# A change to a kernel

A Trainium2 kernel in Tile for eight cores. Each change is traced through the code before it is run; then its result is given, and at the end why.

## The inputs

From the reference program:

~~~python
kernel_name = 'mk_adaln_d1_jaxref_r8_2b9be3'
~~~

The reference program's inputs, by name, type and shape, before any split over the cores:

~~~text
L0_attn_x: bfloat16 [8, 512, 128]
L0_attn_Wq: bfloat16 [128, 128]
L0_attn_bq: bfloat16 [128]
L0_attn_Wk: bfloat16 [128, 128]
L0_attn_bk: bfloat16 [128]
L0_attn_Wv: bfloat16 [128, 128]
L0_attn_bv: bfloat16 [128]
L0_attn_Wp: bfloat16 [128, 128]
L0_attn_bp: bfloat16 [128]
L0_ffn_shared_gate: bfloat16 [256, 128]
L0_ffn_shared_up: bfloat16 [256, 128]
L0_ffn_shared_down: bfloat16 [128, 256]
L0_ffn_gate_w: bfloat16 [8, 128, 256]
L0_ffn_up_w: bfloat16 [8, 128, 256]
L0_ffn_down_w: bfloat16 [8, 256, 128]
L0_ffn_router_w: bfloat16 [8, 128]
L0_ffn_routing_bias: bfloat16 [8]
L0_c: bfloat16 [8, 128]
L0_wmod: bfloat16 [128, 768]
~~~

## The kernel

This version passes the check below.

~~~python
import numpy as np
import ml_dtypes
import concourse.bass as bass
import concourse.tile as tile
from concourse import mybir
BF = mybir.dt.bfloat16
FH = mybir.dt.float16
F32 = mybir.dt.float32
ALU = mybir.AluOpType
ACTF = mybir.ActivationFunctionType
ET = mybir.EngineType
AX = mybir.AxisListType
NH = 16
DH = 8
NE = 8
EPS = 1e-5
NC_ = 4
BANKS = {"S": 3, "y": 1, "m": 1, "P": 4, "sl": 4, "sk": 99}
def input_shard_spec():
    b = ("core_a", "core_b", "hbm")
    return {"L0_attn_x": (b, None, None), "L0_c": (b, None)}
def _consts():
    ident = np.eye(128, dtype=np.float32)
    hm = (np.arange(128)[:, None] // DH == np.arange(NH)[None, :]).astype(np.float32)
    iota = np.broadcast_to(np.arange(NE, dtype=np.float32)[None, :], (128, NE))
    b = np.concatenate([ident, hm, iota], axis=1).astype(ml_dtypes.bfloat16)
    return np.concatenate([ident.astype(np.float16).view(np.uint16), b.view(np.uint16)], axis=1).view(ml_dtypes.bfloat16)
LAT = {"T": 190.0, "A": 190.0, "V": 140.0, "G": 80.0, "D": 1800.0}
SAME = {"T": 0.0, "A": 120.0, "V": 130.0, "G": 60.0, "D": 0.0}
LOOK = {"V": 400.0}
BOUND = 70.0
NWARM = 75
WSTEP = 107.0
XS = ("dma", "dma", "pe", "pe")
XE = ("V", "V", "V", "V")
HP_ = ("VGV", "VGV", "VVV", "VVV")
UM = ("VVV", "VVV", "AAA", "AAA")
SLACK = 60.0
class Buf:
    def __init__(self, tag, make):
        self.tag, self.make, self.users, self.t = tag, make, [], None
    def __getitem__(self, k):
        if self.t is None:
            self.t = self.make()
        return self.t[k]
class Plan:
    def __init__(self):
        self.ops = []
        self.lastw = {}
        self.readers = {}
    def op(self, e, dur, fn, r="", w="", p=0.0, bufs=(), at=0.0):
        o = dict(i=len(self.ops), w=w, e=e, dur=dur, fn=fn, p=p, bufs=list(bufs), at=at, deps=set())
        for n in r.split():
            assert n in self.lastw, n
            o["deps"].add(self.lastw[n])
            self.readers.setdefault(n, []).append(o["i"])
        for n in w.split():
            if n in self.lastw:
                o["deps"].add(self.lastw[n])
            o["deps"].update(x for x in self.readers.get(n, ()) if x != o["i"])
            self.lastw[n] = o["i"]
            self.readers[n] = []
        o["deps"].discard(o["i"])
        for b in o["bufs"]:
            b.users.append(o["i"])
        self.ops.append(o)
        return o
    def run(self, look=150.0):
        ops = self.ops
        n = len(ops)
        fin = [None] * n
        sta = [None] * n
        free = dict.fromkeys("TAVGD", 0.0)
        slots = {t: [0.0] * k for t, k in BANKS.items()}
        held = {}
        left = {}
        for o in ops:
            for b in o["bufs"]:
                left[id(b)] = len(b.users)
        todo = {e: [o for o in ops if o["e"] == e] for e in "TAVGD"}
        order = []
        def ready(o):
            t = o["at"]
            for d in o["deps"]:
                if fin[d] is None:
                    return None
                de = ops[d]["e"]
                t = max(t, fin[d] + (SAME[de] if de == o["e"] else LAT[de]))
            for b in o["bufs"]:
                if id(b) not in held:
                    if not slots[b.tag]:
                        return None
                    t = max(t, min(slots[b.tag]))
            return t
        while len(order) < n:
            best = None
            for e in "DTAVG":
                c = []
                for o in todo[e]:
                    t = ready(o)
                    if t is not None:
                        c.append((max(t, free[e]), o["p"], o["i"], o))
                if not c:
                    continue
                t0 = min(x[0] for x in c)
                c.sort(key=lambda z: (z[1], z[2]))
                x = next(z for z in c if z[0] <= t0 + look)
                if e in LOOK:
                    u = next((z for z in c if z[0] <= t0 + LOOK[e]), x)
                    if u[1] < -50000:
                        x = u
                for z in c:
                    if z[0] + (z[3]["dur"](z[0]) if callable(z[3]["dur"]) else z[3]["dur"]) <= x[0] + (SLACK if x[1] < -50000 else 0.0):
                        x = z
                        break
                if best is None or x[0] < best[0]:
                    best = x
            assert best is not None, "planner deadlock"
            t, _, _, o = best
            d = o["dur"](t) if callable(o["dur"]) else o["dur"]
            sta[o["i"]], fin[o["i"]] = t, t + d
            free[o["e"]] = t + d
            todo[o["e"]].remove(o)
            order.append(o)
            for b in o["bufs"]:
                if id(b) not in held:
                    s = min(slots[b.tag])
                    slots[b.tag].remove(s)
                    held[id(b)] = 0.0
                held[id(b)] = max(held[id(b)], t + d + LAT[o["e"]])
                left[id(b)] -= 1
                if left[id(b)] == 0:
                    slots[b.tag].append(held[id(b)])
        order.sort(key=lambda o: (sta[o["i"]], o["i"]))
        self.sta, self.fin = sta, fin
        return order
def mmc(n):
    return lambda t: n * (0.835 if t < 4930 else 0.425 if t < 8350 else 0.515)
def kernel(tc, ins, outs):
    nc = tc.nc
    out = outs[0]
    V, A, T, G, S = nc.vector, nc.scalar, nc.tensor, nc.gpsimd, nc.sync
    cst = nc.inline_tensor(_consts(), name="cst")
    pl = Plan()
    op = pl.op
    with (
        tc.sbuf_pool(name="w", bufs=1) as wp,
        tc.sbuf_pool(name="s", bufs=4) as sp,
        tc.sbuf_pool(name="pt", bufs=4) as pp,
        tc.tile_pool(name="dram", bufs=1, space=bass.MemoryType.DRAM) as dp,
        tc.psum_pool(name="ps", bufs=3) as ps,
        tc.psum_pool(name="ps1", bufs=1) as ps1,
    ):
        def sb(shape, dt, name):
            return wp.tile(shape, dt, name=name)
        x = sb([128, 4, 128], BF, "x")
        w4 = sb([128, 4, 128], BF, "w4")
        ct = sb([128, 1], BF, "ct")
        cs = sb([128, 280], BF, "cs")
        wmod = sb([128, 768], BF, "wmod")
        b4 = sb([128, 4], BF, "b4")
        bb = sb([128, 4], F32, "bb")
        rw = sb([8, 128], BF, "rw")
        rbb = sb([128, 8], BF, "rbb")
        gw = sb([128, 9, 256], BF, "gw")
        uw = sb([128, 9, 256], BF, "uw")
        dw = sb([128, 9, 2, 128], BF, "dw")
        sg = sb([128, 2, 128], BF, "sg")
        su = sb([128, 2, 128], BF, "su")
        sd = sb([128, 256], BF, "sd")
        mhalf = sb([128, 4], F32, "mhalf")
        eb = sb([128, 4], F32, "eb")
        onesh = sb([128, 128], FH, "onesh")
        vaug = sb([128, 4, NH, 9], FH, "vaug")
        identh = cs[:, 0:128].bitcast(FH)
        ident = cs[:, 128:256]
        hm = cs[:, 256:272]
        iota = cs[:, 272:280]
        every = [sb([128, 8, 128], BF, "every%d" % c) for c in range(NC_)]
        cc = []
        def ps_buf(tag, shape, dt, name):
            pool = ps if tag == "S" else ps1
            return Buf(tag, lambda: pool.tile(shape, dt, name=name, tag=tag))
        def load(eng, dst, src, name, at):
            op("D", 0.0, lambda: eng.dma_start(out=dst, in_=src), w=name, at=at, p=len(pl.ops))
        dmas = [
            (S, x[:], ins["L0_attn_x"][0].rearrange("(p j) c -> p j c", j=4), "x", 2230),
            (A, wmod[:], ins["L0_wmod"][:, :], "wmod", 3000),
            (S, ct[:], ins["L0_c"].rearrange("a k -> k a"), "ct", 3000),
            (A, cs[:], cst[:, :], "cs", 3350),
            (S, w4[:, 0], ins["L0_attn_Wq"][:, :], "wq", 3700),
            (S, w4[:, 1], ins["L0_attn_Wk"][:, :], "wk", 4050),
            (G, b4[:, 0:1], ins["L0_attn_bq"][:].unsqueeze(1), "bq", 3900),
            (G, b4[:, 1:2], ins["L0_attn_bk"][:].unsqueeze(1), "bk", 4050),
            (S, w4[:, 2], ins["L0_attn_Wv"][:, :], "wv", 4400),
            (S, w4[:, 3], ins["L0_attn_Wp"][:, :], "wp", 4800),
            (S, b4[:, 2:3], ins["L0_attn_bv"][:].unsqueeze(1), "bv", 5200),
            (S, b4[:, 3:4], ins["L0_attn_bp"][:].unsqueeze(1), "bp", 5600),
            (S, sg[:], ins["L0_ffn_shared_gate"].rearrange("(p i) h -> p i h", i=2), "sg", 6200),
            (S, su[:], ins["L0_ffn_shared_up"].rearrange("(p i) h -> p i h", i=2), "su", 6600),
            (S, sd[:], ins["L0_ffn_shared_down"][:, :], "sd", 7000),
            (S, rw[:], ins["L0_ffn_router_w"][:, :], "rw", 7400),
            (S, rbb[:], ins["L0_ffn_routing_bias"][:].partition_broadcast(128), "rbb", 7800),
            (S, gw[:, 0:8], ins["L0_ffn_gate_w"].rearrange("e h i -> h e i"), "gw", 9800),
            (S, uw[:, 0:8], ins["L0_ffn_up_w"].rearrange("e h i -> h e i"), "uw", 11400),
            (S, dw[:, 0:8], ins["L0_ffn_down_w"].rearrange("e (p i) h -> p e i h", i=2), "dw", 13000),
        ]
        for eng, dst, src, nm, at in dmas:
            eng.dma_start(out=dst, in_=src)
            op("D", 0.0, lambda: None, w=nm, at=at - 1800.0, p=-1e7)
        zz = sb([128, 128], BF, "zz")
        warm = ps_buf("y", [128, 128], F32, "warm")
        op("V", 40, lambda: V.memset(zz[:], 0.0), w="zz", at=300, p=-1e6)
        for i in range(NWARM):
            op("T", mmc(128), lambda: T.matmul(warm[:, 0:128], zz[:], zz[:], start=True, stop=True), r="zz", bufs=[warm], at=300 + WSTEP * i, p=1e9)
        P0 = -1000.0
        k_ = [P0]
        def nxt():
            k_[0] += 1
            return k_[0]
        e1 = sb([128, 1], F32, "e1")
        cT = sb([128, 2], BF, "cT")
        sw = sb([128, 4, 128], FH, "sw")
        al = sb([128, 4], F32, "al")
        wT = sb([128, 4, 128], FH, "wT")
        mod = sb([128, 6], F32, "mod")
        op("G", 31, lambda: G.memset(mhalf[:], -0.5), w="mhalf", at=2500, p=nxt())
        op("G", 31, lambda: G.memset(eb[:], float(np.exp(-1.0))), w="eb", at=2500, p=nxt())
        op("A", 94, lambda: A.activation(e1[:], ct[:], ACTF.Exp, scale=-1.0), r="ct", w="e1", p=nxt())
        st1 = sb([128, 4, 6], F32, "st1")
        mv1 = sb([128, 4, 2], F32, "mv1")
        rs1 = [sb([128, 2], F32, "rs1_%d" % g) for g in range(2)]
        for g in range(2):
            for j in (2 * g, 2 * g + 1):
                op("V", 202, lambda j=j: V.bn_stats(st1[:, j], x[:, j]), r="x", w="st1%d" % j, p=nxt())
            for j in (2 * g, 2 * g + 1):
                op("V", 75, lambda j=j: V.bn_aggr(mv1[:, j], st1[:, j]), r="st1%d" % j, w="mv1%d" % j, p=nxt())
            op("G", 175, lambda g=g: G.tensor_scalar(rs1[g][:], mv1[:, 2 * g : 2 * g + 2, 1], EPS, None, ALU.add), r="mv1%d mv1%d" % (2 * g, 2 * g + 1), w="rs1%d" % g, p=nxt())
            op("G", 664, lambda g=g: G.tensor_tensor(rs1[g][:], rs1[g][:], mhalf[:, 0:2], ALU.pow), r="mhalf", w="rs1%d" % g, p=nxt())
        op("V", 69, lambda: V.tensor_scalar(e1[:], e1[:], 1.0, None, ALU.add), w="e1", p=P0 - 10)
        op("V", 75, lambda: V.reciprocal(e1[:], e1[:]), w="e1", p=P0 - 9)
        op("V", 69, lambda: V.tensor_scalar(cT[:, 0:1], ct[:], e1[:], None, ALU.mult), r="ct e1", w="cT", p=P0 - 8)
        op("V", 69, lambda: V.scalar_tensor_tensor(cT[:, 1:2], ct[:], e1[:], cT[:, 0:1], ALU.mult, ALU.subtract), r="ct e1", w="cT", p=P0 - 7)
        for i, n_ in enumerate("qk"):
            op("A", 200, lambda i=i: A.activation(sw[:, i], w4[:, i], ACTF.Sign), r="w" + n_, w="sw" + n_, p=nxt())
        op("G", 125, lambda: G.tensor_copy(bb[:, 0:2], b4[:, 0:2]), r="bq bk", w="bbqk", p=nxt() + 1)
        op("V", 335, lambda: V.tensor_reduce(al[:, 0:2], w4[:, 0:2], AX.X, ALU.add, apply_absolute_value=True), r="wq wk", w="alqk", p=-900)
        op("V", 70, lambda: V.tensor_scalar(al[:, 0:2], al[:, 0:2], 1.0 / 128, None, ALU.mult), w="alqk", p=-900)
        wtp = ps_buf("S", [128, 4, 512], FH, "wtp")
        for i in range(2):
            op("T", mmc(128), lambda i=i: T.transpose(wtp[:, 0, i * 128 : (i + 1) * 128], sw[:, i], identh), r="sw%s cs" % "qk"[i], w="wtp%d" % i, bufs=[wtp], p=nxt())
        op("A", 264, lambda: A.copy(wT[:, 0:2].rearrange("p a b -> p (a b)"), wtp[:, 0, 0:256]), r="wtp0 wtp1", w="wTqk", bufs=[wtp], p=nxt())
        mps = ps_buf("S", [128, 2, 512], F32, "mps")
        def f_mps():
            for i in range(6):
                T.matmul(mps[:, 0, 2 * i : 2 * i + 2], wmod[:, i * 128 : (i + 1) * 128], cT[:], start=True, stop=True)
        op("T", 170, f_mps, r="cT wmod", w="mps", bufs=[mps], p=nxt())
        op("V", 77, lambda: V.tensor_reduce(mod[:], mps[:, 0, 0:12].rearrange("p (i z) -> p i z", z=2), AX.X, ALU.add), r="mps", w="mod", bufs=[mps], p=nxt())
        op("V", 70, lambda: V.tensor_scalar(mod[:, 1::3], mod[:, 1::3], 1.0, None, ALU.add), w="mod", p=nxt())
        op("A", 200, lambda: A.activation(sw[:, 2], w4[:, 2], ACTF.Sign), r="wv", w="swv", p=nxt())
        vtp = ps_buf("m", [128, 256], FH, "vtp")
        op("T", mmc(128), lambda: T.transpose(vtp[:, 0:128], sw[:, 2], identh), r="swv cs", w="vtp", bufs=[vtp], p=nxt())
        nm1 = sb([128, 1], F32, "nm1")
        op("V", 70, lambda: V.scalar_tensor_tensor(nm1[:], mv1[:, 3:4, 0], -1.0, rs1[1][:, 1:2], ALU.mult, ALU.mult), r="mv13 rs11", w="nm1", p=nxt())
        xn = [sb([128, 128], FH, "xn1_%d" % j) for j in range(4)]
        op("A", 387, lambda: A.activation(xn[3][:], x[:, 3], ACTF.Identity, scale=rs1[1][:, 1:2], bias=nm1[:]), r="x rs11 nm1", w="xn3", p=nxt())
        for j in range(3):
            op("V", 223, lambda j=j: V.tensor_scalar(xn[j][:], x[:, j], mv1[:, j, 0:1], rs1[j // 2][:, j % 2 : j % 2 + 1], ALU.subtract, ALU.mult),
               r="x mv1%d rs1%d" % (j, j // 2), w="xn%d" % j, p=nxt())
        op("A", 158, lambda: A.copy(wT[:, 2], vtp[:, 0:128]), r="vtp", w="wTv", bufs=[vtp], p=nxt() + 20)
        hTs = [sb([128, 256], FH, "hT%d" % i) for i in range(2)]
        tps = [ps_buf("S", [128, 2, 1024], FH, "tp1_%d" % i) for i in range(2)]
        def tpa(i):
            return tps[i][:, 0]
        for j in range(4):
            op("T", mmc(128), lambda j=j: T.transpose(tpa(j // 2)[:, (j % 2) * 128 : (j % 2) * 128 + 128], xn[j][:], identh),
               r="xn%d cs" % j, w="tp1%d" % j, bufs=[tps[j // 2]], p=nxt())
        op("V", 319, lambda: V.tensor_scalar(hTs[0][:], tpa(0)[:, 0:256], mod[:, 1:2], mod[:, 0:1], ALU.mult, ALU.add),
           r="tp10 tp11 mod", w="hT0", bufs=[tps[0]], p=nxt())
        op("A", 451, lambda: A.activation(hTs[1][:], tpa(1)[:, 0:256], ACTF.Identity, scale=mod[:, 1:2], bias=mod[:, 0:1]),
           r="tp12 tp13 mod", w="hT1", bufs=[tps[1]], p=nxt())
        q0 = sb([128, 128], FH, "q0")
        q1 = sb([128, 384], FH, "q1")
        ks = [sb([128, 256], FH, "k%d" % i) for i in range(2)]
        kp0 = ps_buf("S", [128, 2, 512], F32, "kp0")
        qp0 = ps_buf("S", [128, 2, 512], F32, "qp0")
        op("T", mmc(256), lambda: T.matmul(kp0[:, 0, 0:256], wT[:, 1], hTs[0][:], start=True, stop=True), r="wTqk hT0", w="kp0", bufs=[kp0], p=nxt())
        op("T", mmc(128), lambda: T.matmul(qp0[:, 0, 0:128], wT[:, 0], hTs[0][:, 0:128], start=True, stop=True), r="wTqk hT0", w="qp0", bufs=[qp0], p=nxt())
        op("A", 451, lambda: A.activation(ks[0][:], kp0[:, 0, 0:256], ACTF.Identity, scale=al[:, 1:2], bias=bb[:, 1:2]), r="kp0 alqk bbqk", w="k0", bufs=[kp0], p=nxt())
        op("V", 319, lambda: V.tensor_scalar(q0[:], qp0[:, 0, 0:128], al[:, 0:1], bb[:, 0:1], ALU.mult, ALU.add), r="qp0 alqk bbqk", w="q0", bufs=[qp0], p=nxt())
        kp1 = ps_buf("S", [128, 2, 512], F32, "kp1")
        qp1 = ps_buf("m", [128, 512], F32, "qp1")
        op("T", mmc(256), lambda: T.matmul(kp1[:, 0, 0:256], wT[:, 1], hTs[1][:], start=True, stop=True), r="wTqk hT1", w="kp1", bufs=[kp1], p=nxt())
        op("A", 451, lambda: A.activation(ks[1][:], kp1[:, 0, 0:256], ACTF.Identity, scale=al[:, 1:2], bias=bb[:, 1:2]), r="kp1 alqk bbqk", w="k1", bufs=[kp1], p=nxt())
        op("G", 283, lambda: G.memset(vaug[:, :, :, 8:9], 1.0), w="va0 va1", at=3000, p=nxt())
        op("G", 135, lambda: G.memset(onesh[:], 1.0), w="onesh", at=3000, p=nxt())
        vps = ps_buf("m", [128, 512], F32, "vps")
        def f_v(i):
            for s in (2 * i, 2 * i + 1):
                T.matmul(vps[:, s * 128 : (s + 1) * 128], hTs[s // 2][:, (s % 2) * 128 : (s % 2) * 128 + 128], wT[:, 2], start=True, stop=True)
        for i in range(2):
            op("T", mmc(256), lambda i=i: f_v(i), r="wTv hT%d" % i, w="vps%d" % i, bufs=[vps], p=500 + i)
        for i in range(2):
            op("V", 331, lambda i=i: V.tensor_copy(vaug[:, 2 * i : 2 * i + 2, :, 0:8], vps[:, i * 256 : (i + 1) * 256].rearrange("p (s h d) -> p s h d", s=2, h=NH)),
               r="vps0 vps1", w="va%d" % i, bufs=[vps], p=500 + i)
        def f_q1():
            T.matmul(qp1[:, 0:128], wT[:, 0], hTs[0][:, 128:256], start=True, stop=True)
            T.matmul(qp1[:, 128:384], wT[:, 0], hTs[1][:], start=True, stop=True)
        op("T", mmc(384), f_q1, r="wTqk hT0 hT1", w="qp1", bufs=[qp1], p=-100)
        op("V", 590, lambda: V.tensor_scalar(q1[:], qp1[:, 0:384], al[:, 0:1], bb[:, 0:1], ALU.mult, ALU.add), r="qp1 alqk bbqk", w="q1a q1b", bufs=[qp1], p=-440 + 45)
        qma = sb([128, NH, 128], FH, "qma")
        qmb = sb([128, NH, 384], FH, "qmb")
        for h in range(NH):
            op("V", 163, lambda h=h: V.tensor_scalar(qma[:, h], q0[:], hm[:, h : h + 1], None, ALU.mult), r="q0 cs", w="qa%d" % h, p=-450 + 10 * h if h < 4 else 10 * h)
        op("G", 2900, lambda: G.memset(qmb[:].bitcast(F32), 0.0), w=" ".join("qb%d" % h for h in range(NH)), at=2900, p=-600)
        for h in range(NH):
            op("D", 600, lambda h=h: S.dma_start(out=qmb[DH * h : DH * h + DH, h], in_=q1[DH * h : DH * h + DH, :]), r="q1a q1b", w="qb%d" % h, p=5000 + 10 * h)
        q2 = sb([128, 512], BF, "q2")
        k2 = sb([128, 512], BF, "k2")
        mx = sb([16, 2], F32, "mx")
        vb = sb([16, 1], F32, "vb")
        vbh = sb([16, 1], BF, "vbh")
        ones16 = sb([16, 128], BF, "ones16")
        unsafe = sb([128, 1], mybir.dt.int32, "unsafe")
        yfb = sb([128, 4, 128], FH, "yfb")
        FP = 6000.0
        op("G", 30, lambda: G.memset(ones16[:], 1.0), w="ones16", at=5000, p=FP)
        op("G", 240, lambda: G.memset(yfb[:].bitcast(F32), 0.0), w="yfb", at=5000, p=FP + 5)
        op("G", 380, lambda: G.tensor_tensor(q2[:, 0:128], q0[:], q0[:], ALU.mult), r="q0", w="q2a", p=FP)
        op("G", 1000, lambda: G.tensor_tensor(q2[:, 128:512], q1[:], q1[:], ALU.mult), r="q1a q1b", w="q2b", p=FP + 1)
        for i in range(2):
            op("G", 650, lambda i=i: G.tensor_tensor(k2[:, i * 256 : i * 256 + 256], ks[i][:], ks[i][:], ALU.mult), r="k%d" % i, w="k2%d" % i, p=FP)
        for i, (src, rr) in enumerate(((q2, "q2a q2b"), (k2, "k20 k21"))):
            nb = ps_buf("m", [128, 512], F32, "nb%d" % i)
            op("T", lambda t: 220 + mmc(512)(t), lambda src=src, nb=nb: T.matmul(nb[0:16, :], hm, src[:], start=True, stop=True), r="cs " + rr, w="nb%d" % i, bufs=[nb], p=FP)
            op("V", 602, lambda nb=nb, i=i: V.reduce_max(mx[:, i : i + 1], nb[0:16, :], AX.X), r="nb%d" % i, w="mx%d" % i, bufs=[nb], p=FP)
        op("V", 70, lambda: V.tensor_tensor(vb[:], mx[:, 0:1], mx[:, 1:2], ALU.mult), r="mx0 mx1", w="vb", p=FP)
        op("V", 70, lambda: V.tensor_scalar(vb[:], vb[:], 1.0 / (DH * BOUND * BOUND), None, ALU.mult), w="vb", p=FP)
        op("V", 70, lambda: V.tensor_tensor(vb[:], vb[:], vb[:], ALU.mult), w="vb", p=FP)
        op("V", 70, lambda: V.tensor_tensor(vbh[:], vb[:], vb[:], ALU.mult), r="vb", w="vbh", p=FP)
        nf = ps_buf("m", [128, 512], F32, "nf")
        op("T", 250, lambda: T.matmul(nf[:, 0:1], ones16[:], vbh[:], start=True, stop=True), r="ones16 vbh", w="nf", bufs=[nf], p=FP)
        ok = sb([128, 1], F32, "ok")
        op("V", 70, lambda: V.tensor_scalar(ok[:], nf[:, 0:1], 1.0, None, ALU.is_lt), r="nf", w="ok", bufs=[nf], p=FP)
        op("V", 70, lambda: V.tensor_scalar(unsafe[:], ok[:], -1.0, 1.0, ALU.mult, ALU.add), r="ok", w="unsafe", p=FP)
        def f_guard():
            rv = nc.values_load(unsafe[0:1, 0:1], min_val=0, max_val=1)
            with tc.If(rv > 0):
                for j in range(4):
                    with tc.For_i(0, NH) as h:
                        qh = sb([128, 128], FH, "fb_q%d" % j)
                        dd = sb([128, 512], F32, "fb_d%d" % j)
                        pt = sb([128, 512], FH, "fb_p%d" % j)
                        mr = sb([128, 2], F32, "fb_m%d" % j)
                        V.tensor_scalar(qh[:], q0[:] if j == 0 else q1[:, j * 128 - 128 : j * 128], hm[:, bass.ds(h, 1)], None, ALU.mult)
                        sp_ = ps1.tile([128, 512], F32, name="fb_s%d" % j, tag="m")
                        for i in range(2):
                            T.matmul(sp_[:, i * 256 : i * 256 + 256], qh[:], ks[i][:], start=True, stop=True)
                        V.reduce_max(mr[:, 0:1], sp_[:], AX.X)
                        V.tensor_scalar(dd[:], sp_[:], mr[:, 0:1], -(DH ** -0.5), ALU.subtract, ALU.mult)
                        G.tensor_tensor(dd[:], eb[:, 0:1].to_broadcast([128, 512]), dd[:], ALU.pow)
                        V.reduce_sum(mr[:, 1:2], dd[:], AX.X)
                        V.reciprocal(mr[:, 1:2], mr[:, 1:2])
                        V.tensor_scalar(pt[:], dd[:], mr[:, 1:2], None, ALU.mult)
                        tp_ = ps1.tile([128, 4, 256], FH, name="fb_t%d" % j, tag="m")
                        for i in range(4):
                            T.transpose(tp_[:, i, 0:128], pt[:, i * 128 : i * 128 + 128], identh)
                        p2 = sb([128, 4, 128], FH, "fb_pt%d" % j)
                        V.tensor_copy(p2[:], tp_[:, :, 0:128])
                        yp_ = ps1.tile([128, 512], F32, name="fb_y%d" % j, tag="m")
                        for i in range(4):
                            T.matmul(yp_[:, 0:8], p2[:, i], vaug[:, i, bass.ds(h, 1), 0:8].rearrange("p a d -> p (a d)"), start=(i == 0), stop=(i == 3))
                        V.tensor_copy(yfb[:, j, bass.ds(h * DH, DH)], yp_[:, 0:8])
        op("T", 500, lambda: None, r="unsafe", w="gT", p=FP)
        op("A", 100, lambda: None, r="unsafe", w="gA", p=FP)
        op("G", 500, lambda: None, r="unsafe", w="gG", p=FP)
        op("V", 500, f_guard, r="unsafe eb cs q0 q1a q1b k0 k1 va0 va1 gT gA gG", w="yfb", p=FP)
        LP = 1000.0
        gabp = sb([128, 2], F32, "gabp")
        dga = sb([128, 128], FH, "dga")
        dgb = sb([128, 128], FH, "dgb")
        s2 = sb([128, 2], F32, "s2")
        apg = sb([128, 1], F32, "apg")
        wpg = sb([128, 128], FH, "wpg")
        gbB = sb([128, 128], F32, "gbB")
        rwT = sb([128, 8], BF, "rwT")
        gg = mod[:, 2::3]
        op("V", 70, lambda: V.tensor_scalar(s2[:], gg, 0.0, 2.0, ALU.is_ge, ALU.mult), r="mod", w="s2", p=LP)
        gf = sb([128, 2], F32, "gf")
        op("V", 70, lambda: V.scalar_tensor_tensor(gf[:], gg, -1.0, gg, ALU.mult, ALU.max), r="mod", w="gf", p=LP)
        op("V", 70, lambda: V.tensor_scalar(gf[:], gf[:], 0.25, None, ALU.max), w="gf", p=LP)
        op("V", 70, lambda: V.scalar_tensor_tensor(gf[:], s2[:], -1.0, gf[:], ALU.add, ALU.mult), r="s2", w="gf", p=LP)
        op("V", 70, lambda: V.tensor_copy(bb[:, 2:4], b4[:, 2:4]), r="bv bp", w="bbvp", p=LP)
        op("V", 335, lambda: V.tensor_reduce(al[:, 2:4], w4[:, 2:4], AX.X, ALU.add, apply_absolute_value=True), r="wv wp", w="alvp", p=LP)
        op("V", 70, lambda: V.tensor_scalar(al[:, 2:4], al[:, 2:4], 1.0 / 128, None, ALU.mult), w="alvp", p=LP)
        op("V", 70, lambda: V.tensor_tensor(apg[:], al[:, 3:4], gf[:, 0:1], ALU.mult), r="alvp gf", w="apg", p=LP)
        op("A", 200, lambda: A.activation(sw[:, 3], w4[:, 3], ACTF.Sign), r="wp", w="swp", p=-600)
        op("V", 163, lambda: V.tensor_scalar(wpg[:], sw[:, 3], apg[:], None, ALU.mult), r="swp apg", w="wpg", p=LP)
        op("V", 70, lambda: V.tensor_tensor(gabp[:, 0:1], gf[:, 0:1], bb[:, 3:4], ALU.mult), r="gf bbvp", w="gabp0", p=LP)
        op("V", 70, lambda: V.tensor_copy(gabp[:, 1:2], gf[:, 1:2]), r="gf", w="gabp1", p=LP - 1)
        op("V", 163, lambda: V.tensor_scalar(dgb[:], identh, gabp[:, 1:2], None, ALU.mult), r="gabp1 cs", w="dgb", p=LP - 1)
        op("V", 163, lambda: V.tensor_scalar(dga[:], identh, gabp[:, 0:1], None, ALU.mult), r="gabp0 cs", w="dga", p=LP)
        t2 = ps_buf("m", [128, 128], F32, "t2")
        op("T", mmc(128), lambda: T.matmul(t2[:, 0:128], onesh[:], dgb[:], start=True, stop=True), r="onesh dgb", w="t2", bufs=[t2], p=LP - 1)
        op("V", 198, lambda: V.tensor_copy(gbB[:], t2[:, 0:128]), r="t2", w="gbB", bufs=[t2], p=LP)
        t3 = ps_buf("m", [128, 1024], BF, "t3")
        def f_t3(i):
            T.transpose(t3[:, i * 128 : (i + 1) * 128], sg[:, i], ident)
            T.transpose(t3[:, 256 + i * 128 : 256 + (i + 1) * 128], su[:, i], ident)
            T.transpose(t3[:, 512 + i * 128 : 512 + (i + 1) * 128], sd[:, i::2], ident)
            if i == 1:
                T.transpose(t3[:, 768:776], rw[:], ident[0:8, 0:8])
        for i in range(2):
            op("T", mmc(384 + 100 * i), lambda i=i: f_t3(i), r="sg su sd rw cs", w="t3", bufs=[t3], p=LP + 1)
        op("V", 198, lambda: V.tensor_copy(dw[:, 8].rearrange("p i h -> p (i h)"), t3[:, 512:768]), r="t3", w="dw8", bufs=[t3], p=LP + 2)
        op("V", 198, lambda: V.tensor_copy(gw[:, 8], t3[:, 0:256]), r="t3", w="gw8", bufs=[t3], p=LP + 3)
        op("V", 198, lambda: V.tensor_copy(uw[:, 8], t3[:, 256:512]), r="t3", w="uw8", bufs=[t3], p=LP + 3)
        op("V", 70, lambda: V.tensor_copy(rwT[:], t3[:, 768:776]), r="t3", w="rwT", bufs=[t3], p=LP + 3)
        t1 = ps_buf("m", [128, 256], FH, "t1")
        op("T", mmc(128), lambda: T.transpose(t1[:, 0:128], wpg[:], identh), r="wpg cs", w="t1", bufs=[t1], p=LP + 4)
        op("V", 192, lambda: V.tensor_scalar(wT[:, 3], t1[:, 0:128], al[:, 2:3], None, ALU.mult), r="t1 alvp", w="wTp", bufs=[t1], p=LP + 4)
        op("V", 192, lambda: V.scalar_tensor_tensor(dga[:], t1[:, 0:128], bb[:, 2:3], dga[:], ALU.mult, ALU.add), r="t1 bbvp", w="dga", bufs=[t1], p=LP + 4)
        for e in (8, 0, 1, 2, 3, 4, 5, 6, 7):
            op("G", 625, lambda e=e: G.tensor_tensor(dw[:, e], dw[:, e], gbB[:].unsqueeze(1).to_broadcast([128, 2, 128]), ALU.mult),
               r="gbB dw" if e < 8 else "gbB", w="dw8" if e == 8 else "dw_%d" % e, p=20000 + e)
        scale = DH ** -0.5
        HP = 4
        def attention(c, base):
            yb = ps_buf("y", [128, NH, 9], F32, "y%d" % c)
            for hg in range(NH // HP):
                for s2 in range(2):
                    t = hg * 2 + s2
                    p = base + 1000 * t
                    Sb = ps_buf("S", [128, 2, 512], F32, "S%d_%d" % (c, t))
                    Pb = Buf("P", lambda c=c: pp.tile([128, 2, HP, 128], BF, name="P"))
                    def f_s(Sb=Sb, hg=hg, s2=s2):
                        q_ = (qma if c == 0 else qmb)[:, HP * hg : HP * hg + HP]
                        if c:
                            q_ = q_[:, :, (c - 1) * 128 : c * 128]
                        for b in range(2):
                            T.matmul(Sb[:, b].rearrange("p (h t) -> p h t", h=HP), ks[s2][:, b * 128 : b * 128 + 128], q_, start=True, stop=True)
                    def f_e(Sb=Sb, Pb=Pb):
                        A.activation(Pb[:].rearrange("p a b c -> p (a b c)"), Sb[:].rearrange("p a b -> p (a b)"), ACTF.Exp, scale=scale)
                    def f_av(Pb=Pb, hg=hg, s2=s2):
                        for b in range(2):
                            for i in range(HP):
                                T.matmul(
                                    yb[:, HP * hg + i],
                                    Pb[:, b, i],
                                    vaug[:, 2 * s2 + b, HP * hg + i],
                                    start=(hg == 0 and s2 == 0 and b == 0 and i == 0),
                                    stop=(hg == NH // HP - 1 and s2 == 1 and b == 1 and i == HP - 1),
                                    skip_group_check=True,
                                )
                    qs_ = " ".join("q%s%d" % ("a" if c == 0 else "b", HP * hg + i) for i in range(HP))
                    tk = "%d_%d" % (c, t)
                    op("T", mmc(1024), f_s, r="k%d %s" % (s2, qs_), w="S" + tk, bufs=[Sb], p=p)
                    op("A", 904, f_e, r="S" + tk, w="P" + tk, bufs=[Sb, Pb], p=p)
                    op("T", 205, f_av, r="P%s va%d" % (tk, s2), w="y%d" % c, bufs=[Pb, yb], p=p + 500)
            return yb
        def post(c, yb, p):
            ys = sb([128, NH], F32, "ysum%d" % c)
            yn = sb([128, 128], FH, "yn%d" % c)
            C = str(c)
            mt = "y" if c == NC_ - 1 else "m"
            op("V", 170, lambda: V.reciprocal(ys[:], yb[:, :, 8]), r="y" + C, w="ys" + C, bufs=[yb], p=p)
            op("V", 202, lambda: V.tensor_tensor(yn[:].rearrange("p (h d) -> p h d", h=NH), yb[:, :, 0:8], ys[:].unsqueeze(2).to_broadcast([128, NH, 8]), ALU.mult),
               r="ys%s y%s" % (C, C), w="yn" + C, bufs=[yb], p=p)
            op("V", 190, lambda: V.copy_predicated(yn[:], unsafe[:].to_broadcast([128, 128]), yfb[:, c]), r="unsafe yfb", w="yn" + C, p=p)
            ytp = ps_buf(mt, [128, 256], FH, "ytp" + C)
            yT = sb([128, 128], FH, "yT" + C)
            op("T", mmc(128), lambda: T.transpose(ytp[:, 0:128], yn[:], identh), r="yn%s cs" % C, w="ytp" + C, bufs=[ytp], p=p)
            op("V", 131, lambda: V.tensor_copy(yT[:], ytp[:, 0:128]), r="ytp" + C, w="yT" + C, bufs=[ytp], p=p)
            pps = ps_buf(mt, [128, 128], F32, "pps" + C)
            def f_p():
                T.matmul(pps[:, 0:128], ident, x[:, c], start=True, stop=False)
                T.matmul(pps[:, 0:128], onesh[:], dga[:], start=False, stop=False)
                T.matmul(pps[:, 0:128], yT[:], wT[:, 3], start=False, stop=True)
            op("T", mmc(384), f_p, r="yT%s x onesh dga wTp cs" % C, w="pps" + C, bufs=[pps], p=p)
            x1 = sb([128, 128], F32, "x1_" + C)
            st = sb([128, 6], F32, "st2" + C)
            mv = sb([128, 2], F32, "mv2" + C)
            rs = sb([128, 1], F32, "rs2" + C)
            op("V", 198, lambda: V.bn_stats(st[:], pps[:, 0:128]), r="pps" + C, w="st" + C, bufs=[pps], p=p)
            op("V", 75, lambda: V.bn_aggr(mv[:], st[:]), r="st" + C, w="mv" + C, p=p)
            op("G", 70, lambda: G.tensor_scalar(rs[:], mv[:, 1:2], EPS, None, ALU.add), r="mv" + C, w="rs" + C, p=p)
            op("G", 505, lambda: G.tensor_tensor(rs[:], rs[:], mhalf[:, 0:1], ALU.pow), r="mhalf", w="rs" + C, p=p)
            x2 = sb([128, 128], FH, "x2_" + C)
            op("V", 319, lambda: V.tensor_scalar(x2[:], pps[:, 0:128], mv[:, 0:1], rs[:], ALU.subtract, ALU.mult), r="pps%s mv%s rs%s" % (C, C, C), w="x2" + C, bufs=[pps], p=p)
            op("V", 198, lambda: V.tensor_copy(x1[:], pps[:, 0:128]), r="pps" + C, w="x1" + C, bufs=[pps], p=p + 1)
            tp = ps_buf(mt, [128, 256], FH, "tp2" + C)
            h2 = sb([128, 128], FH, "h2T" + C)
            op("T", mmc(128), lambda: T.transpose(tp[:, 0:128], x2[:], identh), r="x2%s cs" % C, w="tp" + C, bufs=[tp], p=p)
            op("V", 252, lambda: V.tensor_scalar(h2[:], tp[:, 0:128], mod[:, 4:5], mod[:, 3:4], ALU.mult, ALU.add), r="tp%s mod" % C, w="h2" + C, bufs=[tp], p=p)
            lps = ps_buf(mt, [128, 128], F32, "lps" + C)
            op("T", 30, lambda: T.matmul(lps[:, 0:8], h2[:], rwT[:], start=True, stop=True), r="h2%s rwT" % C, w="lps" + C, bufs=[lps], p=p)
            lg = sb([128, 8], F32, "lg" + C)
            m8 = sb([128, 8], F32, "m8" + C)
            i8 = sb([128, 8], mybir.dt.uint32, "i8" + C)
            i2 = sb([128, 2], F32, "i2" + C)
            ex = sb([128, 2], F32, "ex" + C)
            sm = sb([128, 1], F32, "sm" + C)
            mn = sb([128, 2], F32, "mn" + C)
            w0 = sb([128, 8], FH, "w0" + C)
            w1 = sb([128, 8], FH, "w1" + C)
            op("V", 77, lambda: V.tensor_tensor(lg[:], lps[:, 0:8], rbb[:], ALU.add), r="lps%s rbb" % C, w="lg" + C, bufs=[lps], p=p)
            op("V", 77, lambda: V.max(m8[:], lg[:]), r="lg" + C, w="m8" + C, p=p)
            op("G", 670, lambda: G.tensor_tensor(ex[:], eb[:, 0:2], m8[:, 0:2], ALU.pow), r="eb m8" + C, w="ex" + C, p=p)
            op("V", 77, lambda: V.max_index(i8[:], m8[:], lg[:]), r="m8%s lg%s" % (C, C), w="i8" + C, p=p + 1)
            op("V", 70, lambda: V.tensor_copy(i2[:], i8[:, 0:2]), r="i8" + C, w="i2" + C, p=p + 1)
            op("V", 131, lambda: V.tensor_scalar(w0[:], iota, i2[:, 0:1], None, ALU.is_equal), r="cs i2" + C, w="w0" + C, p=p + 1)
            op("V", 131, lambda: V.tensor_scalar(w1[:], iota, i2[:, 1:2], None, ALU.is_equal), r="cs i2" + C, w="w1" + C, p=p + 1)
            op("V", 75, lambda: V.scalar_tensor_tensor(sm[:], ex[:, 0:1], 2.0, ex[:, 1:2], ALU.add, ALU.add), r="ex" + C, w="sm" + C, p=p)
            op("V", 75, lambda: V.reciprocal(sm[:], sm[:]), w="sm" + C, p=p)
            op("V", 75, lambda: V.scalar_tensor_tensor(mn[:], ex[:], 1.0, sm[:].to_broadcast([128, 2]), ALU.add, ALU.mult), r="ex%s sm%s" % (C, C), w="mn" + C, p=p)
            op("V", 131, lambda: V.tensor_scalar(w0[:], w0[:], mn[:, 1:2], None, ALU.mult), r="mn" + C, w="w0" + C, p=p)
            op("V", 138, lambda: V.scalar_tensor_tensor(w0[:], w1[:], mn[:, 0:1], w0[:], ALU.mult, ALU.add), r="mn%s w1%s" % (C, C), w="w0" + C, p=p)
            xs = sb([128, 8, 128], BF, "xs" + C)
            if XS[c] == "pe":
                bps = ps_buf("S", [128, 8, 128], F32, "bps" + C)
                def f_b(g):
                    for i in range(4):
                        e = g * 4 + i
                        T.matmul(bps[:, e], w0[:, e : e + 1].to_broadcast([128, 128]), identh, start=True, stop=True)
                for g in range(2):
                    op("T", mmc(512), lambda g=g: f_b(g), r="cs w0" + C, w="bps%s%d" % (C, g), bufs=[bps], p=p)
                for g in range(2):
                    op("V", 602, lambda g=g: V.tensor_tensor(xs[:, 4 * g : 4 * g + 4], bps[:, 4 * g : 4 * g + 4], h2[:].unsqueeze(1).to_broadcast([128, 4, 128]), ALU.mult),
                       r="bps%s%d h2%s" % (C, g, C), w="xs%s%d" % (C, g), bufs=[bps], p=p + g)
            else:
                wtb = ps_buf(mt, [128, 256], FH, "wtb" + C)
                wt = sb([8, 128], BF, "wt" + C)
                wB = sb([128, 8, 128], BF, "wB" + C)
                wd = dp.tile([8, 128], BF, name="wd" + C)
                op("T", 60, lambda: T.transpose(wtb[0:8, 0:128], w0[:], identh), r="cs w0" + C, w="wtb" + C, bufs=[wtb], p=p)
                op("V", 131, lambda: V.tensor_copy(wt[:], wtb[0:8, 0:128]), r="wtb" + C, w="wt" + C, bufs=[wtb], p=p)
                op("D", 600, lambda: S.dma_start(out=wd[:, :], in_=wt[:]), r="wt" + C, w="wd" + C, p=0)
                op("D", 1400, lambda: S.dma_start(out=wB[:], in_=wd[:, :].partition_broadcast(128)), r="wd" + C, w="wB" + C, p=0)
                for g in range(2):
                    if XE[c] == "V":
                        op("V", 335, lambda g=g: V.tensor_tensor(xs[:, 4 * g : 4 * g + 4], wB[:, 4 * g : 4 * g + 4], h2[:].unsqueeze(1).to_broadcast([128, 4, 128]), ALU.mult),
                           r="wB%s h2%s" % (C, C), w="xs%s%d" % (C, g), p=p + 3000 + g)
                    else:
                        ts = ["xs%s%d_%d" % (C, g, k) for k in range(2)]
                        for k in range(2):
                            e = 4 * g + 2 * k
                            op("G", 640, lambda e=e: G.tensor_tensor(xs[:, e : e + 2], wB[:, e : e + 2], h2[:].unsqueeze(1).to_broadcast([128, 2, 128]), ALU.mult),
                               r="wB%s h2%s" % (C, C), w=ts[k], p=p + 3000 + g)
                        op("D", 0, lambda: None, r=" ".join(ts), w="xs%s%d" % (C, g), at=-9e9, p=-1e9)
            return x1, h2, xs
        def ffn(c, x1, h2, xs, p):
            C = str(c)
            last = c == NC_ - 1
            groups = ((8,), (0, 1, 2, 3), (4, 5, 6, 7))
            hd = sb([128, 9, 2, 128], BF, "hd" + C)
            us = sb([128, 9, 2, 128], BF, "us" + C)
            fin = "P%d_7" % (NC_ - 1)
            o = 0
            hdt = []
            for u, es in enumerate(groups):
                m = len(es)
                w = m * 256
                pu = p + 20 * u
                tk = "%s%d" % (C, u)
                def f_mm(dst, wt, rhs, es=es):
                    for a, e in enumerate(es):
                        for i in range(2):
                            T.matmul(dst()[:, a, i], wt[:, 8, i * 128 : (i + 1) * 128] if e == 8 else wt[:, e, i::2], rhs(e), start=True, stop=True)
                def buf(nm, m=m, tk=tk):
                    return ps_buf("S", [128, 4, 2, 128], F32, nm + "p" + tk)
                def flat(a, m=m):
                    return a[:, 0:m].rearrange("p a i t -> p (a i t)")
                hsl = lambda t, o=o, m=m: t[:, o : o + m].rearrange("p a i t -> p (a i t)")
                o += m
                xr = "" if es[0] == 8 else "xs%s%d" % (C, u - 1)
                ub = buf("U")
                um = UM[c][u]
                op("T", mmc(w), lambda ub=ub, f_mm=f_mm: f_mm(lambda: ub[:], uw, lambda e: h2[:] if e == 8 else xs[:, e]),
                   r="h2%s uw uw8 %s%s" % (C, xr, " useq" if um == "V" else " " + fin), w="U" + tk, bufs=[ub], p=pu + (PU if um == "V" else 0))
                if um == "V":
                    op("V", 68 + 1.042 * w, lambda ub=ub, flat=flat, hsl=hsl: V.tensor_copy(hsl(us), flat(ub[:])), r="U" + tk, w="us%s useq" % tk, bufs=[ub], p=pu + PU)
                elif um == "A":
                    op("A", 52 + 0.833 * w, lambda ub=ub, flat=flat, hsl=hsl: A.copy(hsl(us), flat(ub[:])), r="U" + tk, w="us" + tk, bufs=[ub], p=pu + 1e6 + 10)
                gb = buf("G")
                if c < 2:
                    slt = sb([128, w], BF, "sl" + tk)
                    slb = Buf("sk", lambda slt=slt: slt)
                else:
                    slb = Buf("sl", lambda: sp.tile([128, 1024], BF, name="sl"))
                op("T", mmc(w), lambda gb=gb, f_mm=f_mm: f_mm(lambda: gb[:], gw, lambda e: h2[:]),
                   r="h2%s gw gw8 S%d_7" % (C, NC_ - 1), w="G" + tk, bufs=[gb], p=pu + 1e5)
                op("A", 52 + 0.833 * w, lambda gb=gb, w=w, slb=slb, flat=flat: A.activation(slb[:, 0:w], flat(gb[:]), ACTF.Silu),
                   r="G%s %s tl" % (tk, fin), w="sl" + tk, bufs=[gb, slb], p=pu + 1e6)
                pool = HP_[c][u] == "G"
                if pool:
                    hts = ["hd%s_%d" % (tk, e) for e in range(m)]
                else:
                    hts = ["hd" + tk]
                hdt.append(" ".join(hts))
                for e in range(m) if pool else ():
                    op("G", 640, lambda e=e, slb=slb, o=o, m=m: G.tensor_tensor(
                        hd[:, o - m + e].rearrange("p i t -> p (i t)"), us[:, o - m + e].rearrange("p i t -> p (i t)"), slb[:, e * 256 : e * 256 + 256], ALU.mult),
                       r="us%s sl%s" % (tk, tk), w="hd%s_%d" % (tk, e), bufs=[slb], p=pu)
                if not pool:
                    if um == "X":
                        op("V", 68 + 1.042 * w, lambda w=w, slb=slb, hsl=hsl, ub=ub, flat=flat: V.tensor_tensor(hsl(hd), flat(ub[:]), slb[:, 0:w], ALU.mult),
                           r="U%s sl%s" % (tk, tk), w="hd" + tk, bufs=[slb, ub], p=pu)
                    else:
                        op("V", 68 + 0.521 * w, lambda w=w, slb=slb, hsl=hsl: V.tensor_tensor(hsl(hd), hsl(us), slb[:, 0:w], ALU.mult),
                           r="us%s sl%s" % (tk, tk), w="hd" + tk, bufs=[slb], p=pu)
            acc = ps_buf("m", [128, 512], F32, "acc" + C)
            def f_d(u, es):
                q = 0 if u == 0 else 1 if u == 1 else 5
                for a, e in enumerate(es):
                    for i in range(2):
                        T.matmul(acc[:, 0:128], hd[:, q + a, i], dw[:, e, i], start=(e == 8 and i == 0), stop=(e == 7 and i == 1), skip_group_check=True)
            for u, es in enumerate(groups):
                dr = " ".join("dw8" if e == 8 else "dw_%d" % e for e in es)
                allhd = hdt[u] if last else " ".join(hdt)
                op("T", mmc(len(es) * 256), lambda u=u, es=es: f_d(u, es), r="%s %s" % (allhd, dr), w="acc" + C, bufs=[acc], p=p + 200)
            ob = sb([128, 128], BF, "ob" + C)
            op("V", 202, lambda: V.tensor_tensor(ob[:], acc[:, 0:128], x1[:], ALU.add), r="acc%s x1%s" % (C, C), w="ob" + C, bufs=[acc], p=p)
            def f_out():
                inc = cc[0].remote_dma_broadcast_einops(every[c][:], ob[:], remote_sem=cc[0].sems[c], repeat="R p f -> S p R f")
                cc[0].wait_inc(cc[0].sems[c], inc, acquire=[every[c][:]])
                S.dma_start(out=out.rearrange("b (p j) c -> p b j c", j=4)[:, :, c], in_=every[c][:])
            op("G", 300, f_out, r="ob" + C, w="out" + C, p=p)
        PU = 0.0
        op("D", 0, lambda: None, w="useq")
        PRI = {"att": lambda c: 8000.0 * c + 1000, "post": lambda c: -90000.0 + 100 * c, "ffn": lambda c: 500.0 + 8000 * c}
        ybs = [attention(c, PRI["att"](c)) for c in range(NC_)]
        op("A", 1283, lambda: None, r="P%d_7" % (NC_ - 1), w="tl", p=-1e6)
        for c in range(NC_):
            f = post(c, ybs[c], PRI["post"](c))
            ffn(c, *f, PRI["ffn"](c))
        seq = pl.run()
        with tc.collective(replica_groups=[list(range(8))], shared_outs=[t[:] for t in every], sems=NC_) as ccx:
            cc.append(ccx)
            with tc.manual_schedule(engines={ET.Activation, ET.DVE, ET.Pool, ET.PE}):
                for o in seq:
                    o["fn"]()
~~~

## The check

Each version is built for the chip and then run in the instruction-level simulator with its race detector on. The run must end, and the outputs must be finite and agree with the reference within bounds. A version can fail by a data race, a semaphore race, a deadlock, NaN or inf, wrong values, a read of memory that it has not written, or a refusal by the build. The simulator fills memory that was never written with NaN and refuses most reads of bytes that still belong to an earlier tile. Tile gives a tile its slot at its first write; tiles of one tag take their slots in the order in which the code first writes them, while other ready work may be reordered; a deadlock over slots is found when the kernel is built.

## Change 1, to the kernel above

~~~diff
--- before.py
+++ after.py
@@ -483,8 +483,7 @@
             rs = sb([128, 1], F32, "rs2" + C)
             op("V", 198, lambda: V.bn_stats(st[:], pps[:, 0:128]), r="pps" + C, w="st" + C, bufs=[pps], p=p)
             op("V", 75, lambda: V.bn_aggr(mv[:], st[:]), r="st" + C, w="mv" + C, p=p)
-            op("G", 70, lambda: G.tensor_scalar(rs[:], mv[:, 1:2], EPS, None, ALU.add), r="mv" + C, w="rs" + C, p=p)
-            op("G", 505, lambda: G.tensor_tensor(rs[:], rs[:], mhalf[:, 0:1], ALU.pow), r="mhalf", w="rs" + C, p=p)
+            op("G", 70, lambda: G.tensor_scalar(rs[:], mv[:, 1:2], EPS, -0.5, ALU.add, ALU.pow), r="mv" + C, w="rs" + C, p=p)
             x2 = sb([128, 128], FH, "x2_" + C)
             op("V", 319, lambda: V.tensor_scalar(x2[:], pps[:, 0:128], mv[:, 0:1], rs[:], ALU.subtract, ALU.mult), r="pps%s mv%s rs%s" % (C, C, C), w="x2" + C, bufs=[pps], p=p)
             op("V", 198, lambda: V.tensor_copy(x1[:], pps[:, 0:128]), r="pps" + C, w="x1" + C, bufs=[pps], p=p + 1)
~~~

### Trace

1. The diff has one hunk, inside `post`. Two Pool ops, an add of `EPS` into `rs` and a `pow` of `rs` by `mhalf[:, 0:1]`, become one Pool `tensor_scalar` with immediates `EPS` and `-0.5` and operators `ALU.add`, `ALU.pow`. It touches `rs2_c` tiles ([128, 1] F32), `mv2_c` ([128, 2] F32) and the plan names `mv`, `rs`, `mhalf`. No PSUM bank, semaphore, tag or shape changes.

2. Operand legality. `rs[:]` and `mv[:, 1:2]` are SBUF tiles from `wp`, so the rule of the Trainium skill's PSUM page that GpSimd cannot touch PSUM is kept. Both are [128, 1] F32 with element-aligned starts: `mv[:, 1:2]` begins 4 bytes into its row. Signature: the kernel already calls `V.tensor_scalar(wT..., ALU.mult)`-like forms with one scalar and `V.tensor_scalar(ok..., -1.0, 1.0, ALU.mult, ALU.add)` with two immediates, so the positional order out, in, scalar1, scalar2, op0, op1 matches the new line.

3. Is `ALU.pow` legal on Pool inside a `tensor_scalar`? The printed code uses `pow` on Pool only as `G.tensor_tensor(..., ALU.pow)`: in `rs1`, in `ex`, in the guard and in the removed `rs` op. Pool `tensor_scalar` is used in `rs1` with `ALU.add` and `None`. The combination of a second operator that is `pow` on Pool does not occur elsewhere. The author builds a `mhalf` tile by memset, and `eb` likewise, only to feed `pow` as a tensor operand; in the guard `eb` is even broadcast to [128, 512] as the base. For `eb` there is another reason: the base is the constant and the exponent is data, which an ordinary scalar order would not give. For `mhalf` there is no such reason; the exponent is constant, so a scalar form would be the natural one. That may reflect a build refusal, or a time difference on Pool. The Trainium skill does not say that Pool's `tensor_scalar` lacks `pow`, and no printed line decides it.

4. Values. Before: var + EPS, then raised to -0.5. After: op0 applies first, `(mv + EPS)`, then op1, `(..) ** -0.5`. The `ok`/`unsafe` line confirms order: `-1.0 * ok + 1.0` is mult then add with scalar1 then scalar2. For a variance of 1.0 the result is 1.00001 ** -0.5, about 0.999995, as before. Variance is nonnegative and EPS is positive, so the base is positive and no NaN follows.

5. Dependencies in the plan. New op: `r="mv"+C`, `w="rs"+C`. First trip c=0: `mv0` is last written by `bn_aggr`, so the dependency is there; `rs0` has no earlier writer. Then `x2` reads `pps0 mv0 rs0` and depends on this op. Middle c=2 and last c=3 are the same with their own names and tiles, `rs22`, `rs23`. The removed op read `mhalf`; does anyone still need that name? `rs1` still reads it for g=0,1, and its memset stays. The add's assert `n in self.lastw` is met.

6. Does the planner's order change anything? The removed 505 ns op shifts `sta`, so `order` may differ in the later part. `order` respects `deps`, as an op is ready only when `fin[d]` is set for each. Slot tags: `Buf.make` runs at first use in emitted order. The planner grants a slot only if one is in `slots`, with capacities 3, 1, 1, 4, 4 equal to the pools' depths (`ps` 3 with [128,2,512] F32 of 4 KiB, two banks each: six banks, plus `y` and `m` one each, eight). The order sorts by start time, and a reused slot's start is at least the time `held` recorded, so a later tile's first op follows all users of the earlier one. A planner deadlock would need a tag held by work that cannot progress; could the shift create one? `m` has one slot and is taken by `pps`, `tp2`, `lps` chains; `pps` is held until `x1` and `x2`, and `x2` waits on `rs`, which needs Pool only and no slot. The Pool op is in no cycle; an earlier finish releases `pps` sooner. `acc` takes `m` only once `dw8` and its first `hd` are ready, and what it then still waits on of `dw` and `hd` needs `S` and Pool, not `m`. The three `acc` ops of c=3 use `hdt[u]`, and by then `post` of c=3 has moved to tag `y`. No cycle appears.

7. Same-engine hazards: the removed pair was a Pool read-after-write on one tile. The remaining one reads DVE's `mv` and is read by DVE; Tile generates the semaphores for both edges. `f_out` on Pool keeps c order through `ob`, unconstrained across c; all eight cores run one program, so the order stays equal.

8. Weighing. The riskiest new access is the `pow` operand of Pool's `tensor_scalar`; step 2 closes its memory and shape, step 4 its arithmetic, while step 3 leaves a small chance of refusal that no line supports. The forecast is a pass.

Verdict before the run: it passes the check (chance of passing: 80 in 100).

### Result

The version was refused by the build.

~~~text
AssertionError: tensor_scalar on nc.gpsimd: op0=add and op1=pow must each be one of bypass, add, subtract, mult, max, min, is_equal, is_gt, is_ge, is_le, is_lt, the Pool engine's TENSOR_SCALAR op set (neuron-cc: NCC_IXCG966 "Instruction engine check failed (Pool)"; a bit-vector op pair is a Vector-engine-only form there, NCC_IBIR766). not_equal and the bit-vector ops run on nc.vector.tensor_scalar; divide, pow, mod and abs_max on neither engine's tensor_scalar
~~~

## Why change 1 failed

Another version passed the same check. Against the failing version (the hunks that bear on the fault; 4 others are left out):

~~~diff
--- before.py
+++ after.py
@@ -477,16 +477,17 @@
                 T.matmul(pps[:, 0:128], onesh[:], dga[:], start=False, stop=False)
                 T.matmul(pps[:, 0:128], yT[:], wT[:, 3], start=False, stop=True)
             op("T", mmc(384), f_p, r="yT%s x onesh dga wTp cs" % C, w="pps" + C, bufs=[pps], p=p)
-            x1 = sb([128, 128], F32, "x1_" + C)
+            xc = sb([128, 128], F32, "xc_" + C)
             st = sb([128, 6], F32, "st2" + C)
             mv = sb([128, 2], F32, "mv2" + C)
             rs = sb([128, 1], F32, "rs2" + C)
             op("V", 198, lambda: V.bn_stats(st[:], pps[:, 0:128]), r="pps" + C, w="st" + C, bufs=[pps], p=p)
             op("V", 75, lambda: V.bn_aggr(mv[:], st[:]), r="st" + C, w="mv" + C, p=p)
-            op("G", 70, lambda: G.tensor_scalar(rs[:], mv[:, 1:2], EPS, -0.5, ALU.add, ALU.pow), r="mv" + C, w="rs" + C, p=p)
+            op("V", 70, lambda: V.tensor_scalar(rs[:], mv[:, 1:2], EPS, None, ALU.add), r="mv" + C, w="rs" + C, p=p)
+            op("G", 505, lambda: G.tensor_tensor(rs[:], rs[:], mhalf[:, 0:1], ALU.pow), r="mhalf", w="rs" + C, p=p)
             x2 = sb([128, 128], FH, "x2_" + C)
-            op("V", 319, lambda: V.tensor_scalar(x2[:], pps[:, 0:128], mv[:, 0:1], rs[:], ALU.subtract, ALU.mult), r="pps%s mv%s rs%s" % (C, C, C), w="x2" + C, bufs=[pps], p=p)
-            op("V", 198, lambda: V.tensor_copy(x1[:], pps[:, 0:128]), r="pps" + C, w="x1" + C, bufs=[pps], p=p + 1)
+            op("V", 192, lambda: V.tensor_scalar(xc[:], pps[:, 0:128], mv[:, 0:1], None, ALU.subtract), r="pps%s mv%s" % (C, C), w="xc" + C, bufs=[pps], p=p)
+            op("V", 130, lambda: V.tensor_scalar(x2[:], xc[:], rs[:], None, ALU.mult), r="xc%s rs%s" % (C, C), w="x2" + C, p=p)
             tp = ps_buf(mt, [128, 256], FH, "tp2" + C)
             h2 = sb([128, 128], FH, "h2T" + C)
             op("T", mmc(128), lambda: T.transpose(tp[:, 0:128], x2[:], identh), r="x2%s cs" % C, w="tp" + C, bufs=[tp], p=p)
~~~

The build stops at the one line the change adds, `G.tensor_scalar(rs[:], mv[:, 1:2], EPS, -0.5, ALU.add, ALU.pow)`. The message states the rule: each operator of a `tensor_scalar` on `nc.gpsimd` must be in a printed list, bypass, add, subtract, mult, max, min and five comparisons. Here op0, `ALU.add`, is in the list and op1, `ALU.pow`, is not. The message adds that pow runs on neither engine's `tensor_scalar`, so the Vector engine would not take this form either. The rule comes from the message; the pages given on the Pool and Vector engines list no such operator set.

The assertion depends on the operators alone. Shapes, memory, data values and the planner's order play no part, so it fires when the plan's first such op is emitted.

In the hunk shown of the passing version the fused op is gone. An add remains, now `V.tensor_scalar(rs[:], mv[:, 1:2], EPS, None, ALU.add)`, and the power is again `G.tensor_tensor(rs[:], rs[:], mhalf[:, 0:1], ALU.pow)`, a different instruction whose exponent is a tile. That cures the fault: the same value, (variance + EPS) to the power -0.5, is computed with operators the build accepts. Moving the add to the Vector engine is not needed for that, since the original kernel passed with it on Pool.

On a chip. The build refuses this version, so no program exists and nothing reaches a chip.

The trace in hindsight. Step 3 asked the right question, whether `ALU.pow` is legal on Pool inside a `tensor_scalar`, and noticed that `mhalf` exists only to hold a constant exponent. It then stopped at "no printed line decides it", and step 8 gave the refusal "a small chance". The printed code leaned harder towards refusal than that. Every `ALU.pow` in it is a `G.tensor_tensor`, and the first-norm code pairs `G.tensor_scalar(..., EPS, None, ALU.add)` with a separate 664 ns `pow` although one scalar op would have been the natural form. The exact operator list is not printed before the run, so the code shows a strong hint rather than proof.

Step 2 found the signature legal from a `wT` line and the line that computes `unsafe` from `ok`, but those are Vector instructions with mult and add; they show argument order, not which operators Pool takes. Step 6 calls the `m` chain free of cycles and step 4's arithmetic holds, but neither bears on the refusal.

To carry over. When a change fuses two Pool ops into one `tensor_scalar`, check each operator against the set that instruction accepts on that engine; an operator used in `tensor_tensor` is not thereby allowed in `tensor_scalar`, and a constant tile kept only to feed it is a warning.
